# A change to a kernel

A Trainium2 kernel in Tile for eight cores. Each change is traced through the code before it is run; then its result is given, and at the end why.

## The inputs

The reference program's inputs, by name, type and shape, before any split over the cores:

~~~text
L0_attn_x: bfloat16 [8, 512, 128]
L0_ffn_gate_weight: bfloat16 [64, 128]
L0_ffn_e_bias: bfloat16 [64]
L0_ffn_w1: bfloat16 [64, 64, 128]
L0_ffn_w2: bfloat16 [64, 128, 64]
L0_ffn_w3: bfloat16 [64, 64, 128]
L0_ffn_shared_gate: bfloat16 [128, 128]
L0_ffn_shared_up: bfloat16 [128, 128]
L0_ffn_shared_down: bfloat16 [128, 128]
~~~

## The kernel

This version passes the check below.

~~~python
import ml_dtypes
import numpy as np
import concourse.bass as bass
from concourse import mybir
BF = mybir.dt.bfloat16
FP16 = mybir.dt.float16
F32 = mybir.dt.float32
ACT = mybir.ActivationFunctionType
ALU = mybir.AluOpType
AX = mybir.AxisListType
GROUPS = [list(range(8))]
def input_shard_spec():
    a = ("core_a", "core_b", "hbm")
    return {
        "L0_attn_x": (a, None, None),
        "L0_ffn_w1": (a, None, None),
        "L0_ffn_w2": (a, None, None),
        "L0_ffn_w3": (a, None, None),
    }
def kernel(tc, ins, outs):
    nc = tc.nc
    x, gate, ebias = ins["L0_attn_x"], ins["L0_ffn_gate_weight"], ins["L0_ffn_e_bias"]
    w1, w2, w3 = ins["L0_ffn_w1"], ins["L0_ffn_w2"], ins["L0_ffn_w3"]
    sg, su, sd = ins["L0_ffn_shared_gate"], ins["L0_ffn_shared_up"], ins["L0_ffn_shared_down"]
    out = outs[0]
    bf = ml_dtypes.bfloat16
    ident = np.eye(128, dtype=np.float32)
    c = np.arange(896)[None, :]
    ustep = (c - 384 >= np.arange(128)[:, None]).astype(np.float32)
    cb_np = ustep.astype(bf)
    p = np.arange(128)
    tiny = np.broadcast_to(-(np.arange(64) + 1) * 1e-20, (128, 64)).astype(np.float32)
    hmask = (p[:, None] // 8 == np.arange(16)[None, :]).astype(np.float32)
    ca_np = np.concatenate([ident.astype(bf), hmask.view(bf), hmask.astype(bf)], axis=1)
    cf_np = np.concatenate([tiny, ident], axis=1).astype(np.float32)
    lt_np = -(np.arange(9)[None, :] < np.arange(8)[:, None]).astype(np.float32)
    lt_np[:, 8] = 128.5
    ca_d = nc.inline_tensor(ca_np, name="ca_tab")
    cb_d = nc.inline_tensor(cb_np, name="cb_tab")
    cf_d = nc.inline_tensor(cf_np, name="cf_tab")
    lt_d = nc.inline_tensor(lt_np, name="lt_tab")
    wk_d = nc.dram_tensor("wk_dram", [64, 512], BF)
    xh_d = nc.dram_tensor("xh_dram", [16, 512, 8], BF)
    from contextlib import ExitStack
    BANK = 2048
    with ExitStack() as es:
        cp = es.enter_context(tc.sbuf_pool(name="const", bufs=1))
        wp = es.enter_context(tc.sbuf_pool(name="work", bufs=2))
        fb = es.enter_context(tc.sbuf_pool(name="fb", bufs=1))
        pp = es.enter_context(tc.psum_pool(name="pp", bufs=1))
        def ptile(shape, dt, tag, bank, bufs=1):
            return pp.tile(shape, dt, name=tag, tag=tag, offset=bank * BANK, bufs=bufs)
        def rt(shape, dt=F32):
            return ptile(shape, dt, f"rt{flip[0]}", 7 - flip[0])
        flip = [0]
        nmh = cp.tile([128, 1], F32, name="nmh")
        nc.gpsimd.memset(nmh[:], -0.5)
        euler = cp.tile([128, 1], F32, name="euler")
        nc.gpsimd.memset(euler[:], float(np.e))
        zero = cp.tile([128, 512], BF, name="zero")
        nc.vector.memset(zero[:], 0.0)
        def warm(n, width=512):
            pz = ptile([128, 512], F32, "po", 6)
            for _ in range(n):
                nc.tensor.matmul(pz[:, 0:width], zero[:, 0:128], zero[:, 0:width], start=True, stop=True)
        ones = cp.tile([128, 1], BF, name="ones")
        nc.gpsimd.memset(ones[:], 1.0)
        mean_w = cp.tile([128, 1], BF, name="mean_w")
        nc.gpsimd.memset(mean_w[:], 1.0 / 512)
        xm = cp.tile([128, 4, 16, 128], BF, name="xm")
        nc.vector.memset(xm[:, 0, 8:16], 0.0)
        nc.vector.memset(xm[:, 1], 0.0)
        nc.gpsimd.memset(xm[:, 2:4], 0.0)
        warm(5)
        ca = cp.tile([128, 176], BF, name="ca")
        nc.scalar.dma_start(out=ca[:], in_=ca_d[:, :])
        x_sb = cp.tile([128, 4, 128], BF, name="x_sb")
        nc.sync.dma_start(out=x_sb[:], in_=x[0].rearrange("(k p) d -> p k d", p=128))
        cf = cp.tile([128, 192], F32, name="cf")
        nc.sync.dma_start(out=cf[:], in_=cf_d[:, :])
        idb = ca[:, 0:128]
        hmb = ca[:, 160:176]
        hm = ca[:, 128:160].bitcast(F32)
        tiny_t, idf = cf[:, 0:64], cf[:, 64:192]
        graw = cp.tile([64, 128], BF, name="graw")
        nc.sync.dma_start(out=graw[:], in_=gate[:, :])
        w13raw = cp.tile([128, 2, 4, 128], BF, name="w13raw")
        w2raw = cp.tile([128, 8, 64], BF, name="w2raw")
        nc.sync.dma_start(out=w13raw[:, 0], in_=w1.rearrange("e f h -> (e f) h").rearrange("(q p) h -> p q h", p=128))
        nc.sync.dma_start(out=w13raw[:, 1], in_=w3.rearrange("e f h -> (e f) h").rearrange("(q p) h -> p q h", p=128))
        nc.sync.dma_start(out=w2raw[:], in_=w2.rearrange("e h f -> h e f"))
        eb_b = cp.tile([128, 64], BF, name="eb_b")
        nc.sync.dma_start(out=eb_b[:], in_=ebias[:].unsqueeze(0).broadcast_to([128, 64]))
        sraw = cp.tile([128, 3, 128], BF, name="sraw")
        nc.sync.dma_start(out=sraw[:, 0], in_=sg[:, :])
        nc.sync.dma_start(out=sraw[:, 1], in_=su[:, :])
        nc.sync.dma_start(out=sraw[:, 2], in_=sd[:, :])
        cb = cp.tile([128, 896], BF, name="cb")
        nc.sync.dma_start(out=cb[:], in_=cb_d[:, 0:896])
        ust = cb[:, 0:896]
        pid = nc.sync.partition_id()
        lt = cp.tile([64, 9], F32, name="lt")
        nc.sync.dma_start(out=lt[:], in_=lt_d[bass.ds(pid, 1), :].broadcast_to([64, 9]))
        xT = cp.tile([128, 512], BF, name="xT")
        pts2 = [ptile([128, 256], BF, "tt", 4, 2) for _ in range(2)]
        for k in range(4):
            nc.tensor.transpose(pts2[k // 2][:, (k % 2) * 128 : (k % 2 + 1) * 128], x_sb[:, k], idb)
        pmu = rt([128, 1])
        for k in range(4):
            nc.tensor.matmul(pmu[:], x_sb[:, k], mean_w[:], start=(k == 0), stop=(k == 3))
        nc.vector.tensor_copy(xT[:, 0:256], pts2[0][:])
        nc.scalar.copy(xT[:, 256:512], pts2[1][:])
        wbc = cp.tile([128, 32, 512], BF, name="wbc")
        xsq = wbc[:, 31]
        nc.scalar.activation(xsq, xT[:], ACT.Square)
        def mask(eng, s, h):
            eng.tensor_scalar(xm[:, s, h], xT[:, s * 128 : (s + 1) * 128], hm[:, h : h + 1], None, ALU.mult)
        for h in list(range(8, 16)) + list(range(8)):
            s0 = 0 if h >= 8 else 1
            nc.sync.dma_start(
                out=xm[8 * h : 8 * h + 8, s0:4, h],
                in_=xT[8 * h : 8 * h + 8, s0 * 128 : 512].rearrange("p (s t) -> p s t", t=128),
            )
        for h in range(2):
            mask(nc.vector, 0, h)
        warm(2)
        musum = cp.tile([128, 1], F32, name="musum")
        muf = cp.tile([128, 16], F32, name="muf")
        mub = cp.tile([128, 2, 16], BF, name="mub")
        nc.vector.tensor_copy(musum[:], pmu[:])
        nc.vector.tensor_scalar(muf[:], hm, musum[:], None, ALU.mult)
        nc.vector.tensor_copy(mub[:, 0], muf[:])
        nc.vector.tensor_tensor(mub[:, 1], muf[:], mub[:, 0], ALU.subtract)
        mu2 = cp.tile([128, 16], BF, name="mu2")
        nc.gpsimd.tensor_tensor(mu2[:], mub[:, 0], mub[:, 0], ALU.mult)
        for h in range(2, 8):
            mask(nc.vector, 0, h)
        scr = wbc[:, 24:30].bitcast(F32).rearrange("p (c a) b -> p c (a b)", a=2)
        sco, prd, slow = scr[:, 0], scr[:, 1], scr[:, 2].rearrange("p (s d) -> p s d", s=4)
        bad = cp.tile([128, 64], BF, name="bad")
        badr = cp.tile([128, 1], BF, name="badr")
        c156 = cp.tile([128, 128], BF, name="c156")
        nc.gpsimd.memset(c156[:], 156.0)
        flag = cp.tile([128, 1], mybir.dt.int32, name="flag")
        nc.gpsimd.memset(slow, 0.0)
        mone = cp.tile([128, 1], F32, name="mone")
        nc.gpsimd.memset(mone[:], -1.0)
        def range_check(pnrm):
            for k in range(4):
                nc.tensor.matmul(pnrm[:, k], xsq[:, k * 128 : (k + 1) * 128], hmb, start=True, stop=False)
                nc.tensor.matmul(pnrm[:, k], c156[:], mu2[:], start=False, stop=True)
            nc.vector.tensor_scalar(bad[:], pnrm[:].rearrange("p k h -> p (k h)"), 75.0, 0.0, ALU.is_gt, ALU.add, accum_out=badr[:])
        def range_flag():
            pf = rt([128, 1])
            nc.tensor.matmul(pf[:], c156[:], badr[:], start=True, stop=True)
            nc.vector.tensor_copy(flag[:], pf[:])
        def slow_attention():
            rv = nc.gpsimd.value_load(flag[0:1, 0:1], min_val=0, max_val=156 * 128 * 64)
            with tc.If(rv > 0):
                g = nc.gpsimd
                kb = wbc[:, 0:8].rearrange("p a (b d) -> p (a b) d", d=8)
                kc = wbc[:, 8:24].bitcast(F32).rearrange("p (d a) b -> p d (a b)", a=2)
                def tree(v, n, op):
                    while n > 1:
                        n //= 2
                        if op == ALU.add:
                            g.tensor_tensor(v[..., 0:n], v[..., 0:n], v[..., n : 2 * n], ALU.add)
                        else:
                            g.tensor_tensor(v[..., 0:n], v[..., 0:n], v[..., n : 2 * n], ALU.subtract)
                            g.tensor_scalar(v[..., 0:n], v[..., 0:n], 0.0, None, ALU.max)
                            g.tensor_tensor(v[..., 0:n], v[..., 0:n], v[..., n : 2 * n], ALU.add)
                g.dma_start(out=xh_d.rearrange("h (k p) d -> p k h d", p=128)[:, 0], in_=x_sb[:, 0].rearrange("p (h d) -> p h d", d=8))
                for k in range(1, 4):
                    g.dma_start(out=xh_d.rearrange("h (k p) d -> p k h d", p=128)[:, k], in_=x_sb[:, k].rearrange("p (h d) -> p h d", d=8))
                for h in range(16):
                    g.dma_start(out=kb, in_=xh_d[h : h + 1].broadcast_to([128, 512, 8]))
                    km = fb.tile([128, 8], F32, name="km")
                    g.tensor_copy(kc, kb.rearrange("p k d -> p d k"))
                    tree(kc, 512, ALU.add)
                    g.tensor_scalar(km[:], kc[:, :, 0], 1.0 / 512, None, ALU.mult)
                    g.tensor_tensor(kc, kb.rearrange("p k d -> p d k"), km[:].unsqueeze(2).broadcast_to([128, 8, 512]), ALU.subtract)
                    q = fb.tile([128, 8], F32, name="q")
                    o8 = fb.tile([128, 8], F32, name="o8")
                    for s in range(4):
                        g.tensor_tensor(q[:], x_sb[:, s, h * 8 : h * 8 + 8], km[:], ALU.subtract)
                        g.tensor_scalar(sco, kc[:, 0], q[:, 0:1], None, ALU.mult)
                        for d in range(1, 8):
                            g.tensor_scalar(prd, kc[:, d], q[:, d : d + 1], None, ALU.mult)
                            g.tensor_tensor(sco, sco, prd, ALU.add)
                        g.tensor_copy(prd, sco)
                        tree(prd, 512, ALU.max)
                        g.tensor_scalar(sco, sco, prd[:, 0:1], -87.0, ALU.subtract, ALU.max)
                        g.tensor_tensor(sco, euler[:].broadcast_to([128, 512]), sco, ALU.pow)
                        for d in range(8):
                            g.tensor_tensor(prd, sco, kb[:, :, d], ALU.mult)
                            tree(prd, 512, ALU.add)
                            g.tensor_copy(o8[:, d : d + 1], prd[:, 0:1])
                        tree(sco, 512, ALU.add)
                        g.tensor_tensor(sco[:, 0:1], sco[:, 0:1], mone[:], ALU.pow)
                        g.tensor_scalar(slow[:, s, h * 8 : h * 8 + 8], o8[:], sco[:, 0:1], None, ALU.mult)
        V = cp.tile([128, 64, 9], FP16, name="V")
        ck = cp.tile([128, 64], F32, name="ck")
        PE = {mybir.EngineType.PE}
        def prep_values():
            pkey = rt([128, 4, 16])
            for k in range(4):
                for c in range(2):
                    nc.tensor.matmul(pkey[:, k], xT[:, k * 128 : (k + 1) * 128], mub[:, c], start=(c == 0), stop=(c == 1))
            pnrm = ptile([128, 4, 16], F32, "tt", 4, 2)
            nc.scalar.activation(ck[:], pkey[:].rearrange("p k h -> p (k h)"), ACT.Exp, scale=-1.0)
            nc.vector.tensor_copy(V[:, :, 8], ck[:])
            nc.vector.tensor_tensor(
                V[:, :, 0:8],
                x_sb[:].rearrange("p k (h d) -> p (k h) d", d=8),
                ck[:].unsqueeze(2).broadcast_to([128, 64, 8]),
                ALU.mult,
            )
            range_check(pnrm)
        wmine = cp.tile([128, 3, 512], BF, name="wmine")
        wall = cp.tile([128, 8, 3, 512], BF, name="wall")
        sT = cp.tile([128, 3, 128], BF, name="sT")
        gT = cp.tile([128, 64], F32, name="gT")
        ebp = cp.tile([128, 64], F32, name="ebp")
        def prep_weights():
            for m in range(3):
                ptw = rt([128, 512], BF)
                for q in range(4):
                    src = w13raw[:, m, q] if m < 2 else w2raw[:].rearrange("p e f -> p (e f)")[:, q * 128 : (q + 1) * 128]
                    nc.tensor.transpose(ptw[:, q * 128 : (q + 1) * 128], src, idb)
                    if q == 1:
                        yield
                nc.vector.tensor_copy(wmine[:, m], ptw[:])
                yield
            pts = rt([128, 512], BF)
            for m in range(3):
                nc.tensor.transpose(pts[:, m * 128 : (m + 1) * 128], sraw[:, m], idb)
            nc.tensor.transpose(pts[:, 384:448], graw[:], idb[0:64, 0:64])
            yield
            nc.vector.tensor_copy(sT[:], pts[:, 0:384].rearrange("p (a b) -> p a b", a=3))
            nc.vector.tensor_copy(gT[:], pts[:, 384:448])
            nc.vector.tensor_scalar(ebp[:], eb_b[:], 0.5, None, ALU.add)
            yield
            with tc.collective(replica_groups=GROUPS, shared_outs=[wall[:]], sems=1) as cc:
                (recv,) = cc.sems
                cc.remote_dma_broadcast_einops(
                    wall[:].rearrange("p r m f -> p r (m f)"),
                    wmine[:].rearrange("p m f -> p (m f)"),
                    remote_sem=recv,
                    repeat="R p f -> S p R f",
                )
                yield
                cc.wait_inc(recv, 16, acquire=[wall[:]])
            yield
        x1 = cp.tile([128, 4, 128], F32, name="x1")
        x1T = cp.tile([128, 512], BF, name="x1T")
        Msel = cp.tile([128, 4, 64], BF, name="Msel")
        wTs = cp.tile([64, 512], F32, name="wTs")
        estash = cp.tile([128, 6, 16, 128], BF, name="estash")
        stash_ix = {(1, 0): 0, (2, 0): 1, (3, 0): 2, (2, 1): 3, (3, 1): 4, (3, 2): 5}
        def ln_stats(src):
            st = wp.tile([128, 6], F32, name="st")
            nc.vector.bn_stats(st[:], src)
            return ln_rest(st)
        def ln_rest(st):
            mv = wp.tile([128, 2], F32, name="mv", bufs=3)
            nc.vector.bn_aggr(mv[:], st[:])
            ve = wp.tile([128, 1], F32, name="ve")
            rs = wp.tile([128, 1], F32, name="rs", bufs=3)
            nc.gpsimd.tensor_scalar(ve[:], mv[:, 1:2], 1.0, 1e-5, ALU.mult, ALU.add)
            nc.gpsimd.tensor_tensor(rs[:], ve[:], nmh[:], ALU.pow)
            return mv, rs
        def layernorm(dst, src):
            mv, rs = ln_stats(src)
            nc.vector.tensor_scalar(dst, src, mv[:, 0:1], rs[:], ALU.subtract, ALU.mult)
        units = [(s_, h0, nh) for s_, nh in ((0, 2), (1, 2), (2, 4), (3, 8)) for h0 in range(0, 16, nh)]
        def scores(s, h0, nh):
            nk = 4 - s
            w = nh * 128
            ps = ptile([128, 1024], F32, "S", 0, 2)
            for jj in range(nk):
                for c in range(0, w, 512):
                    c1 = min(w, c + 512)
                    nc.tensor.matmul(
                        ps[:, jj * w + c : jj * w + c1],
                        xT[:, (s + jj) * 128 : (s + jj + 1) * 128],
                        xm[:, s, h0 : h0 + nh].rearrange("p h t -> p (h t)")[:, c:c1],
                        start=True,
                        stop=True,
                    )
            es_t = wp.tile([128, 1024], BF, name="es_t", bufs=5)
            nc.scalar.activation(es_t[:, 0 : nk * w], ps[:, 0 : nk * w], ACT.Exp)
            return es_t
        def keep_transposed(s, h0, nh, es_t):
            nk = 4 - s
            if nk == 1:
                return
            ptt = ptile([128, nk - 1, nh, 128], BF, "tt", 4, 2)
            for jj in range(1, nk):
                for i in range(nh):
                    nc.tensor.transpose(ptt[:, jj - 1, i], es_t[:, (jj * nh + i) * 128 : (jj * nh + i + 1) * 128], idb)
            i0 = stash_ix[(s + 1, s)]
            nc.vector.tensor_copy(estash[:, i0 : i0 + nk - 1, h0 : h0 + nh], ptt[:])
        def pv(s, h0, nh, es_t, po):
            for i in range(nh):
                h = h0 + i
                for j in range(4):
                    lhs = (
                        es_t[:, ((j - s) * nh + i) * 128 : ((j - s) * nh + i + 1) * 128]
                        if j >= s
                        else estash[:, stash_ix[(s, j)], h]
                    )
                    nc.tensor.matmul(po[:, h], lhs, V[:, j * 16 + h], start=(j == 0), stop=(j == 3))
        def route(s, po):
            rc = wp.tile([128, 16], F32, name="rc")
            nc.vector.reciprocal(rc[:], po[:, :, 8])
            yield None
            att = wp.tile([128, 128], F32, name="att")
            nc.vector.tensor_tensor(
                att[:].rearrange("p (h d) -> p h d", d=8),
                po[:, :, 0:8],
                rc[:].unsqueeze(2).broadcast_to([128, 16, 8]),
                ALU.mult,
            )
            yield None
            nc.vector.copy_predicated(att[:], flag[:].broadcast_to([128, 128]), slow[:, s])
            yield None
            yield 0
            ys = wp.tile([128, 128], F32, name="ys", bufs=3)
            nc.vector.tensor_tensor(ys[:], att[:], x_sb[:, s], ALU.add)
            yield None
            st = wp.tile([128, 6], F32, name="st")
            nc.vector.bn_stats(st[:], ys[:])
            yield None
            mv, rs = ln_rest(st)
            yield 1
            nc.vector.tensor_scalar(x1[:, s], ys[:], mv[:, 0:1], rs[:], ALU.subtract, ALU.mult)
            yield None
            yield 2
            p1 = rt([128, 128])
            nc.tensor.transpose(p1[:], x1[:, s], idf)
            yield 3
            x1Tf = wp.tile([128, 128], F32, name="x1Tf")
            nc.scalar.copy(x1Tf[:], p1[:])
            nc.scalar.copy(x1T[:, s * 128 : (s + 1) * 128], p1[:])
            yield 4
            pl = ptile([128, 64], F32, "U", 0, 4) if s == 1 else rt([128, 64])
            nc.tensor.matmul(pl[:], x1Tf[:], gT[:], start=True, stop=True)
            th = wp.tile([128, 64], F32, name="th", bufs=4)
            nc.scalar.activation(th[:], pl[:], ACT.Tanh, scale=0.5)
            sc = wp.tile([128, 64], F32, name="sc", bufs=4)
            nc.gpsimd.tensor_scalar(sc[:], th[:], 0.5, 0.5, ALU.mult, ALU.add)
            yield 5
            sfc = wp.tile([128, 64], F32, name="sfc", bufs=3)
            nc.vector.scalar_tensor_tensor(sfc[:], th[:], 0.5, ebp[:], ALU.mult, ALU.add)
            yield None
            m8 = wp.tile([128, 8, 8], F32, name="m8")
            for gidx in range(8):
                nc.vector.max(m8[:, gidx], sfc[:, gidx * 8 : (gidx + 1) * 8])
                yield None
            gs = wp.tile([128, 8], F32, name="gs")
            nc.vector.tensor_tensor(gs[:], m8[:, :, 0], m8[:, :, 1], ALU.add)
            yield None
            gm = wp.tile([128, 8], F32, name="gm")
            nc.vector.max(gm[:], gs[:])
            yield None
            yield 6
            tmp = wp.tile([128, 64], F32, name="tmp", bufs=4)
            nc.vector.scalar_tensor_tensor(
                tmp[:].rearrange("p (a b) -> p a b", b=8),
                gs[:].unsqueeze(2).broadcast_to([128, 8, 8]),
                gm[:, 3:4],
                sfc[:].rearrange("p (a b) -> p a b", b=8),
                ALU.is_ge,
                ALU.mult,
            )
            yield None
            nc.vector.tensor_tensor(tmp[:], tmp[:], tiny_t, ALU.add)
            yield None
            t8 = wp.tile([128, 8], F32, name="t8", bufs=4)
            nc.vector.max(t8[:], tmp[:])
            yield None
            nc.vector.tensor_scalar(Msel[:, s], tmp[:], t8[:, 7:8], None, ALU.is_ge)
            yield None
            yield 7
            wu = wp.tile([128, 64], F32, name="wu", bufs=4)
            den = wp.tile([128, 1], F32, name="den", bufs=4)
            nc.vector.scalar_tensor_tensor(wu[:], tmp[:], t8[:, 7:8], sc[:], ALU.is_ge, ALU.mult, accum_out=den[:])
            yield None
            nc.vector.tensor_scalar(den[:], den[:], 1e-20, 0.4, ALU.add, ALU.mult)
            yield None
            nc.vector.reciprocal(den[:], den[:])
            yield None
            (nc.gpsimd if s == 0 else nc.vector).tensor_scalar(wu[:], wu[:], den[:], None, ALU.mult)
            yield 8
            pw = rt([64, 128])
            nc.tensor.transpose(pw[:], wu[:], idf)
            yield 9
            nc.scalar.copy(wTs[:, s * 128 : (s + 1) * 128], pw[:])
            yield 10
        def run(b, stage):
            flip[0] = 1 if b == 3 else 0 if b == 2 else flip[0]
            while done[b] < stage:
                got = next(R[b])
                if got is not None:
                    done[b] = got
        def chase(first, second):
            while done[first[0]] < first[1]:
                for b, stage in (first, second):
                    if done[b] < stage:
                        flip[0] = 1 if b == 3 else 0 if b == 2 else flip[0]
                        got = next(R[b])
                        if got is not None:
                            done[b] = got
        done = {}
        prs = cp.tile([128, 17, 2, 512], BF, name="prs")
        def wtile(j, m):
            return sT[:, m] if j == 32 else wall[:, j // 4, m, (j % 4) * 128 : (j % 4 + 1) * 128]
        ffn_units = [(q, t) for t in range(2) for q in range(17)]
        gu = {}
        def ffn_mm(k, fill=0):
            q, t = ffn_units[k]
            tok = slice(256 * t, 256 * t + 256)
            n = 2 if q < 16 else 1
            pair = []
            for m in range(2):
                pm = ptile([128, 2, 256], F32, "G", 4, 2) if m == 0 else ptile([128, 2, 256], F32, "U", 0, 4)
                for _ in range(fill):
                    nc.tensor.matmul(pm[:].rearrange("p a b -> p (a b)"), zero[:, 0:128], zero[:], start=True, stop=True)
                for i in range(n):
                    nc.tensor.matmul(pm[:, i], wtile(2 * q + i, m), x1T[:, tok], start=True, stop=True)
                pair.append(pm)
            gu[k] = pair
        halves = {}
        def ffn_act(k, pool):
            n = 2 if ffn_units[k][0] < 16 else 1
            pg, pu = gu.pop(k)
            sl = wp.tile([128, 2, 256], BF, name="sl", bufs=4)
            nc.scalar.activation(sl[:, 0:n], pg[:, 0:n], ACT.Silu)
            if pool:
                ub = wp.tile([128, 2, 256], BF, name="ub", bufs=3)
                nc.scalar.copy(ub[:, 0:n], pu[:, 0:n])
                pu = ub
            halves[k] = sl, pu, pool
        def ffn_mul(k):
            q, t = ffn_units[k]
            n = 2 if q < 16 else 1
            sl, pu, pool = halves.pop(k)
            (nc.gpsimd if pool else nc.vector).tensor_tensor(
                prs[:, q, 0:n, 256 * t : 256 * t + 256], pu[:, 0:n], sl[:, 0:n], ALU.mult
            )
        pws = prep_weights()
        R = {}
        plan = {
            8: [(0, 0)], 9: [(0, 1)], 10: [(0, 2)], 11: [(0, 4)], 12: [(0, 5)], 13: [(0, 6)], 14: [(0, 7)], 15: [(0, 8)],
            16: [(1, 0)], 17: [(1, 1), (0, 10)], 18: [(1, 2)], 19: [(1, 4)], 20: [(1, 5)],
        }
        mixed = {mybir.EngineType.PE, mybir.EngineType.Activation, mybir.EngineType.DVE, mybir.EngineType.Pool}
        with tc.manual_schedule(engines=mixed):
            ets = {0: scores(*units[0])}
            ets[1] = scores(*units[1])
            prep_values()
            po = {}
            for n in range(21):
                if n == 1:
                    range_flag()
                if n == 4:
                    slow_attention()
                if n + 2 < len(units):
                    ets[n + 2] = scores(*units[n + 2])
                if n < len(units):
                    keep_transposed(*units[n], ets[n])
                if n > 0:
                    u = units[n - 1]
                    if u[1] == 0:
                        flip[0] = u[0] % 2
                        po[u[0]] = ptile([128, 16, 9], F32, f"po{flip[0]}", 6 + flip[0])
                    pv(*u, ets.pop(n - 1), po[u[0]])
                    for _ in range({2: 1, 3: 1, 4: 2, 5: 1, 6: 2, 7: 1, 8: 1, 20: 1}.get(n, 0)):
                        next(pws)
                    if units[n][0] != u[0]:
                        R[u[0]], done[u[0]] = route(u[0], po[u[0]]), -1
                for b, stage in plan.get(n, []):
                    run(b, stage)
            def mm(*ks):
                for k in ks:
                    ffn_mm(k)
            def am(k, pool):
                ffn_act(k, pool)
                ffn_mul(k)
            flip[0] = 1
            po[3] = ptile([128, 16, 9], F32, "po1", 7)
            R[3], done[3] = route(3, po[3]), -1
            pv(*units[20], ets.pop(20), po[3])
            chase((2, 1), (1, 7))
            pv(*units[21], ets.pop(21), po[3])
            mm(0, 1)
            ffn_act(0, True)
            chase((3, 1), (1, 7))
            run(2, 2)
            ffn_mul(0)
            mm(2)
            ffn_act(1, True)
            run(2, 4)
            run(1, 7)
            mm(3)
            ffn_mul(1)
            ffn_act(2, True)
            run(3, 2)
            run(2, 5)
            mm(4)
            run(3, 4)
            ffn_mul(2)
            chase((2, 7), (1, 8))
            am(3, True)
            run(3, 5)
            mm(5)
            am(4, True)
            flip[0] = 0
            run(1, 10)
            chase((3, 7), (2, 8))
            flip[0] = 0
            pn = ptile([64, 1], F32, "po", 6)
            for s in range(4):
                nc.tensor.matmul(pn[:], Msel[:, s], ones[:], start=(s == 0), stop=(s == 3))
            cmine = cp.tile([64, 1], F32, name="cmine")
            nc.vector.tensor_copy(cmine[:], pn[:])
            call = cp.tile([64, 9, 1], F32, name="call")
            nc.gpsimd.memset(call[:, 8], 1.0)
            with tc.collective(replica_groups=GROUPS, shared_outs=[call[:, 0:8]], sems=1) as cc:
                (recv,) = cc.sems
                cc.remote_dma_broadcast_einops(call[:, 0:8], cmine[:], remote_sem=recv, repeat="R p f -> S p R f")
                pc = ptile([64, 512], F32, "po", 6)
                for s in range(4):
                    nc.tensor.matmul(pc[:], Msel[:, s], ust[:, 384 - 128 * s : 896 - 128 * s], start=(s == 0), stop=(s == 3))
                am(5, True)
                mm(6)
                run(2, 10)
                am(6, False)
                mm(7)
                run(3, 8)
                am(7, False)
                mm(8)
                flip[0] = 0
                for _ in range(2):
                    next(R[3])
                am(8, True)
                mm(9)
                cc.wait_inc(recv, 16, acquire=[call[:, 0:8]])
            cl = cp.tile([64, 9], F32, name="cl")
            thr = cp.tile([64, 1], F32, name="thr")
            nc.vector.scalar_tensor_tensor(
                cl[:], call[:].rearrange("p r f -> p (r f)"), 1.0, lt[:], ALU.mult, ALU.mult, accum_out=thr[:]
            )
            wk = cp.tile([64, 512], BF, name="wk")
            nc.vector.scalar_tensor_tensor(wk[:], pc[:], thr[:], wTs[:], ALU.is_le, ALU.mult)
            nc.sync.dma_start(out=wk_d[:, :], in_=wk[:])
            for t in range(2):
                for q0, q1 in ((0, 3), (3, 8), (8, 16)):
                    for h in range(2):
                        nc.sync.dma_start(
                            out=wbc[64 * h : 64 * h + 64, 2 * q0 : 2 * q1, 256 * t : 256 * t + 256],
                            in_=wk_d[4 * q0 : 4 * q1, 256 * t : 256 * t + 256]
                            .rearrange("(j e) t -> e j t", e=2)[h]
                            .unsqueeze(0)
                            .broadcast_to([64, 2 * (q1 - q0), 256]),
                        )
            fin = cp.tile([128, 4, 128], BF, name="fin")
            every = cp.tile([128, 4, 8, 128], BF, name="every")
            def weigh(q, t, pool):
                tok = slice(256 * t, 256 * t + 256)
                (nc.gpsimd if pool else nc.vector).tensor_tensor(
                    prs[:, q, :, tok], prs[:, q, :, tok], wbc[:, 2 * q : 2 * q + 2, tok], ALU.mult
                )
            def open_acc(n):
                acc = ptile([128, 2, 128], F32, "pacc", 6, 2)
                w = n * 128
                nc.tensor.matmul(
                    acc[:].rearrange("p a b -> p (a b)")[:, 0:w], zero[:, 0:128], zero[:, 0:w], start=True, stop=False, skip_group_check=True
                )
                return acc
            def ffn_out(q, t, blocks, acc, last=False):
                for i in range(2 if q < 16 else 1):
                    for n, s in enumerate(blocks):
                        lhs = prs[:, q, i, 256 * t + s * 128 : 256 * t + (s + 1) * 128]
                        nc.tensor.matmul(acc[:, n], lhs, wtile(2 * q + i, 2), start=False, stop=last, skip_group_check=True)
            def finish(acc, blocks):
                k = len(blocks)
                y2 = wp.tile([128, 2, 128], F32, name="y2")
                nc.vector.tensor_tensor(y2[:, 0:k], acc[:, 0:k], x1[:, blocks[0] : blocks[0] + k], ALU.add)
                stats = [ln_stats(y2[:, i]) for i in range(k)]
                for i, (mv, rs) in enumerate(stats):
                    nc.vector.tensor_scalar(fin[:, blocks[i]], y2[:, i], mv[:, 0:1], rs[:], ALU.subtract, ALU.mult)
            def send(cc, b, sem):
                cc.remote_dma_broadcast_einops(every[:, b], fin[:, b], remote_sem=sem, repeat="R p f -> S p R f")
            def store(b):
                nc.sync.dma_start(out=out.rearrange("r (k p) d -> k p r d", p=128)[b], in_=every[:, b])
            order = [16] + list(range(16))
            on_pool = lambda q: q % 4 == 3
            acc0 = None
            m = 0
            for k in range(9, 34):
                if k + 1 < 34:
                    ffn_mm(k + 1)
                am(k, k % 4 == 0)
                if k >= 16:
                    if m < 16:
                        weigh(m, 0, on_pool(m))
                    if acc0 is None:
                        acc0 = open_acc(2)
                    if k == 20:
                        ffn_out(16, 0, (0, 1), acc0)
                    if m >= 3 and m - 3 < 16:
                        ffn_out(m - 3, 0, (0, 1), acc0, m - 3 == 15)
                    m += 1
            for q in range(m - 3, 16):
                ffn_out(q, 0, (0, 1), acc0, q == 15)
            finish(acc0, (0, 1))
            for q in (3, 7, 11, 15):
                weigh(q, 1, True)
            acc2 = open_acc(1)
            ffn_out(16, 1, (0,), acc2)
            with tc.collective(replica_groups=GROUPS, shared_outs=[every[:, 0:2]], sems=1) as cc:
                (recv,) = cc.sems
                send(cc, 0, recv)
                send(cc, 1, recv)
                for q in range(16):
                    if not on_pool(q):
                        weigh(q, 1, False)
                    ffn_out(q, 1, (0,), acc2, q == 15)
                cc.wait_inc(recv, 32, acquire=[every[:, 0:2]])
            store(0)
            store(1)
            acc3 = open_acc(1)
            with tc.collective(replica_groups=GROUPS, shared_outs=[every[:, 2], every[:, 3]], sems=2) as cc:
                recv2, recv3 = cc.sems
                finish(acc2, (2,))
                for q in order:
                    ffn_out(q, 1, (1,), acc3, q == 15)
                send(cc, 2, recv2)
                finish(acc3, (3,))
                send(cc, 3, recv3)
                cc.wait_inc(recv2, 16, acquire=[every[:, 2]])
                store(2)
                cc.wait_inc(recv3, 16, acquire=[every[:, 3]])
            store(3)
~~~

## The check

Each version is built for the chip and then run in the instruction-level simulator with its race detector on. The run must end, and the outputs must be finite and agree with the reference within bounds. A version can fail by a data race, a semaphore race, a deadlock, NaN or inf, wrong values, a read of memory that it has not written, or a refusal by the build. The simulator fills memory that was never written with NaN and refuses most reads of bytes that still belong to an earlier tile. Tile gives a tile its slot at its first write; tiles of one tag take their slots in the order in which the code first writes them, while other ready work may be reordered; a deadlock over slots is found when the kernel is built.

## Change 1, to the kernel above

~~~diff
--- before.py
+++ after.py
@@ -434,10 +434,10 @@
         def ffn_act(k, pool):
             n = 2 if ffn_units[k][0] < 16 else 1
             pg, pu = gu.pop(k)
-            sl = wp.tile([128, 2, 256], BF, name="sl", bufs=4)
+            sl = wp.tile([128, 2, 256], BF, name="sl", bufs=8)
             nc.scalar.activation(sl[:, 0:n], pg[:, 0:n], ACT.Silu)
             if pool:
-                ub = wp.tile([128, 2, 256], BF, name="ub", bufs=3)
+                ub = wp.tile([128, 2, 256], BF, name="ub", bufs=6)
                 nc.scalar.copy(ub[:, 0:n], pu[:, 0:n])
                 pu = ub
             halves[k] = sl, pu, pool
@@ -493,32 +493,42 @@
             pv(*units[20], ets.pop(20), po[3])
             chase((2, 1), (1, 7))
             pv(*units[21], ets.pop(21), po[3])
+            A, M = ffn_act, ffn_mul
             mm(0, 1)
-            ffn_act(0, True)
+            A(0, True)
             chase((3, 1), (1, 7))
             run(2, 2)
-            ffn_mul(0)
+            M(0)
             mm(2)
-            ffn_act(1, True)
+            A(1, True)
+            mm(3)
+            A(2, True)
             run(2, 4)
             run(1, 7)
-            mm(3)
-            ffn_mul(1)
-            ffn_act(2, True)
+            M(1)
             run(3, 2)
+            mm(4)
+            A(3, True)
             run(2, 5)
-            mm(4)
             run(3, 4)
-            ffn_mul(2)
+            M(2)
+            mm(5)
             chase((2, 7), (1, 8))
-            am(3, True)
+            A(4, True)
+            M(3)
             run(3, 5)
-            mm(5)
-            am(4, True)
+            mm(6)
+            A(5, True)
+            M(4)
             flip[0] = 0
             run(1, 10)
+            mm(7)
+            A(6, True)
+            M(5)
             chase((3, 7), (2, 8))
-            flip[0] = 0
+            mm(8)
+            A(7, True)
+            M(6)
             pn = ptile([64, 1], F32, "po", 6)
             for s in range(4):
                 nc.tensor.matmul(pn[:], Msel[:, s], ones[:], start=(s == 0), stop=(s == 3))
@@ -529,22 +539,26 @@
             with tc.collective(replica_groups=GROUPS, shared_outs=[call[:, 0:8]], sems=1) as cc:
                 (recv,) = cc.sems
                 cc.remote_dma_broadcast_einops(call[:, 0:8], cmine[:], remote_sem=recv, repeat="R p f -> S p R f")
+                M(7)
+                mm(9)
+                A(8, False)
+                flip[0] = 0
+                run(2, 10)
+                run(3, 8)
+                M(8)
+                mm(10)
+                A(9, False)
                 pc = ptile([64, 512], F32, "po", 6)
                 for s in range(4):
                     nc.tensor.matmul(pc[:], Msel[:, s], ust[:, 384 - 128 * s : 896 - 128 * s], start=(s == 0), stop=(s == 3))
-                am(5, True)
-                mm(6)
-                run(2, 10)
-                am(6, False)
-                mm(7)
-                run(3, 8)
-                am(7, False)
-                mm(8)
+                M(9)
+                mm(11)
+                A(10, False)
                 flip[0] = 0
-                for _ in range(2):
-                    next(R[3])
-                am(8, True)
-                mm(9)
+                run(3, 10)
+                mm(12)
+                A(11, False)
+                M(10)
                 cc.wait_inc(recv, 16, acquire=[call[:, 0:8]])
             cl = cp.tile([64, 9], F32, name="cl")
             thr = cp.tile([64, 1], F32, name="thr")
@@ -598,10 +612,12 @@
             on_pool = lambda q: q % 4 == 3
             acc0 = None
             m = 0
-            for k in range(9, 34):
+            M(11)
+            for k in range(12, 34):
                 if k + 1 < 34:
-                    ffn_mm(k + 1)
-                am(k, k % 4 == 0)
+                    mm(k + 1)
+                A(k, k % 4 == 0)
+                M(k)
                 if k >= 16:
                     if m < 16:
                         weigh(m, 0, on_pool(m))
~~~

### Trace

1. The diff, in order.
   - `sl` goes from bufs 4 to 8 and `ub` from 3 to 6 in `wp` (SBUF).
   - The block from `A, M = ffn_act, ffn_mul` to `pn` reorders `mm`, `A`, `M`, `run` and `chase`. This touches tags "G" (banks 4 and 5), "U" (banks 0 to 3), `rt0` (bank 7) and `rt1` (bank 6). It drops one `flip[0] = 0` before `pn`.
   - The count collective moves `pc` (tag "po", bank 6) after `run(2, 10)` and `run(3, 8)`. It replaces two `next(R[3])` by `run(3, 10)` and adds units up to `mm(12)` and `A(11, False)`.
   - The last loop gains `M(11)` and starts at 12.

2. SBUF space. `sl` is 2*256*2 = 1024 bytes per slot, so it grows by 4096; `ub` grows by 3072. The large constants are `xm` 16384, `wbc` 32768, `wall` 24576, `estash` 24576, `prs` 34816 and `every` 8192. With the smaller tiles, `cp` comes to about 165700 bytes. `wp` comes to about 36100: `es_t` 10240, `sl` 8192, `ub` 6144, `y2` 2048 and the rest. `fb` adds 96. The sum is about 201900 bytes. The Trainium skill's SBUF page gives about 208 KiB usable, which is 212992 bytes, so roughly 11 KiB is left. Space closes.

3. Could "G" or "U" deadlock in the new order? `mm(k)` needs the "G" slot of k-2, freed by `A(k-2)`, and the "U" slot of k-4.
   - First trips: `mm(0, 1)`, `A(0)`, `M(0)`, `mm(2)`, `A(1)`, `mm(3)`, `A(2)`. `mm(2)` follows `A(0)` and `mm(3)` follows `A(1)`.
   - Middle: `mm(9)` follows `A(7)`; `mm(11)` follows `A(9)`.
   - Last: `mm(33)` is issued at k=32, after `A(31)`.
   - With pool True the `ub` copy frees "U" inside `A`. With False, `M(k)` frees it: `M(8)` comes before `mm(12)`. `M(11)` sits before the loop, and its "U" slot is next wanted by `mm(15)`.
   
   At most two or three entries of `halves` are live against 8 `sl` slots. No cycle arises here.

4. Are the indices whole? `A` runs 0 to 11 by hand, then 12 to 33 in the loop. `M` runs 0 to 10 by hand, 11 before the loop, and the rest inside it. `mm(12)` is issued in the collective and `mm(k + 1)` gives 13 to 33. Each `gu` and `halves` entry is popped once. Units with k >= 17 read tokens 256 to 511 of `x1T`, which `run(2, 4)` and `run(3, 4)` have written by then. GpSimd reads the `ub` copy in SBUF rather than PSUM, so the operands are legal. `weigh` still starts at k=16.

5. Banks 6 and 7 before `pn`. `rt` picks `f"rt{flip[0]}"` at bank `7 - flip[0]`. `run(2, 4)` sets flip 0, so `p1` goes to bank 7, where `po[3]` (tag `po1`) was held. `po[3]` was last read by `att` in `chase((3, 1), (1, 7))`, which is earlier. `run(3, 4)` uses bank 6, whose `po[2]` was consumed by `chase((2, 1), ...)`. `run(1, 10)` follows `flip[0] = 0`, and `run` leaves flip alone for b=1, so its `pw` is in bank 7. `chase((3, 7), (2, 8))` contains no `rt`. `pn` names tag "po" directly, so the dropped `flip[0] = 0` has no effect there.

6. Inside the collective, up to `pc`. `run(2, 10)` sets flip 0, so its `pw` is `rt0`, bank 7. `run(3, 8)` sets flip 1, but stages 7 to 8 use no `rt`. `pc` then takes the "po" slot in bank 6 after `cmine` has read `pn`. Writing [64, 512] fp32, `pc` fills the 2048 bytes of bank 6 on its 64 partitions. Its only reader is `wk`: `nc.vector.scalar_tensor_tensor(wk[:], pc[:], thr[:], wTs[:], ALU.is_le, ALU.mult)`, after the wait.

7. After `pc`: does `run(3, 10)` do what the two `next(R[3])` did? The line `flip[0] = 0` stands before it, which suggests bank 7 is meant. The first line of `run` is `flip[0] = 1 if b == 3 else 0 if b == 2 else flip[0]`, and with b=3 it sets flip to 1 again. `done[3]` is 8, so `next(R[3])` executes `pw = rt([64, 128])` with flip 1: tag `rt1`, offset `(7 - 1) * 2048`, bank 6. The removed lines called `next(R[3])` directly, bypassing `run`, so flip stayed 0 and `pw` went to bank 7.

8. What follows from `pw` in bank 6? `pw` is 512 bytes on 64 partitions at the start of bank 6, over bytes that `pc` holds. In the printed code, tags at one offset ("po", `po0`, `rt1`, "pacc") take turns, each written after the last read of the one before. The first write of `pw` therefore has to wait for the release of `pc`, which happens when `wk` has read it.
   - `wk` reads all of `wTs[:]`.
   - `wTs[:, 384:512]` is written by `nc.scalar.copy(wTs[:, s * 128 : (s + 1) * 128], pw[:])` for s=3.
   - That copy waits for the transpose into `pw`.
   
   So `pw` waits for `wk`, `wk` for the copy, and the copy for `pw`. The cycle holds for any ordering, and PE's order under `manual_schedule` also places `mm(12)` behind the stalled transpose.

9. Could `wk` avoid that dependence? `wTs` is one tile, and s=3 has no other writer, since `run(3, 10)` is the sole place where stages 9 and 10 of `R[3]` run. `pc` has no copy elsewhere. The cycle stands.

10. Remaining place: `wait_inc(recv, 16, ...)` keeps its count and its single broadcast, so its semaphore arithmetic is unchanged.

11. Weighing. Space, "G"/"U" slots, unit indices and the semaphore close. The bank choice in `run(3, 10)` does not: it puts `pw` on bank 6 while `pc` lives, and `pc` cannot be released until `pw` has been used. The forecast is a deadlock over the slot, found when the kernel is built. A less likely form, if the overlap were not held back, would be `pc` being overwritten and then read.

Verdict before the run: it deadlocks (chance of passing: 4 in 100).

### Result

The version deadlocked.

~~~text
concourse.bass_interp.DeadlockException: Deadlock detected!
Tile rt1_10724 (needed by I-10725, InstMatmult from kernel.py::396) is waiting for a slot of tag 'rt1' (without tag= or offset=, a tile's tag is its name) of pool 'pp' (bufs=1); live tiles on the bytes of that tag's free slots: po_10710.
If tiles on the same bytes must be live at the same time, give one of them other bytes, for example with offset= or a larger ring window.
Core 0, ins I-10726, InstTensorCopy from kernel.py::398 deadlocked waiting for instruction I-10725, InstMatmult from kernel.py::396 to complete in instruction I-10726
Core 0, ins I-10728, InstMatmult from kernel.py::430 deadlocked waiting for instruction I-10725, InstMatmult from kernel.py::396 to start in instruction I-10728
Core 0, ins I-10729, InstMatmult from kernel.py::430 deadlocked waiting for instruction I-10728, InstMatmult from kernel.py::430 to start in instruction I-10729
Core 0, ins I-10731, InstMatmult from kernel.py::430 deadlocked waiting for instruction I-10729, InstMatmult from kernel.py::430 to start in instruction I-10731
Core 0, ins I-10734, InstActivation from kernel.py::438 deadlocked waiting for instruction I-10726, InstTensorCopy from kernel.py::398 to start in instruction I-10734
Core 0, ins I-10741, InstTensorScalarPtr from kernel.py::569 deadlocked waiting for instruction I-10726, InstTensorCopy from kernel.py::398 to complete in instruction I-10741
Core 0, ins I-10742, InstDMACopy from kernel.py::570 deadlocked waiting for instruction I-10741, InstTensorScalarPtr from kernel.py::569 to complete in instruction I-10742
Core 0, ins I-10743, InstDMACopy from kernel.py::574 deadlocked waiting for instruction I-10742, InstDMACopy from kernel.py::570 to complete in instruction I-10743
Core 0, ins I-10744, InstDMACopy from kernel.py::574 deadlock
~~~

## Trying a fix

Steps 7 and 8 found it: `rt1_10724`, first written by I-10725 (`::396`), is `pw` in bank 6; live `po_10710` is `pc`. I-10726 (`::398`) fills `wTs`, for which I-10741 (`::569`, `wk`) waits. Two direct `next(R[3])` calls keep flip 0, so `pw` takes bank 7.

~~~diff
--- before.py
+++ after.py
@@ -556,5 +556,6 @@
                 A(10, False)
                 flip[0] = 0
-                run(3, 10)
+                for _ in range(2):
+                    next(R[3])
                 mm(12)
                 A(11, False)
~~~

`done[3]` is 8, so two steps run stages 9 and 10. With flip 0, `pw` is `rt0` in bank 7, last held by the `pw` of `run(2, 10)`, whose copy comes earlier. `pc` keeps bank 6 until `wk` reads it. `run(1, 10)` and `run(2, 10)` already use bank 7. "G" and "U" slots stay free in time and space is unchanged. The remaining risk is a fault that the early stop hid in the reordered units. Chance of passing: 90 in 100.

The patched version passed the check.

The passing run confirms the cause: with flip left at 0, `pw` takes bank 7 and the deadlock is gone, though the patched version was not run on a chip. The patch cures the fault and adds no order. It gives up only the call through `run`; the reordering, the deeper `sl` and `ub` and the later `pc` stay. The other `run` calls that reach `pw`, `run(0, 10)`, `run(1, 10)` and `run(2, 10)`, need no mending.

## Why change 1 failed

The deciding rule comes from the message: a tile gets no slot while a live tile holds its bytes, even under another tag. Before the change, calling `next(R[3])` directly left `flip[0] = 0` in force, so `pw` was never placed over the live `pc`. A deadlock over slots is found when the kernel is built, so nothing reaches a chip.

The trace in hindsight. Steps 7 to 9 decided it, and they hold. Step 3 is only loose in "At most two or three entries of `halves` are live": the count never passes two, which it reaches where `A(k)` is written before `M(k-1)`. The byte total in step 2 was estimated; the patched version, with the same pools, settles that it fits. Step 11's less likely form, an overwritten `pc`, is settled too: the build held the overlap back.

To carry over. When direct `next(R[b])` calls are replaced by a helper such as `run`, check what state the helper resets, here `flip[0]`, and whether the bank it then picks still holds a tile whose last reader needs the new result.
